# Windowed attention, compressed-key attention and a group-gated mixture of experts

A Trainium2 kernel in raw Bass, and a series of changes to it. Each change is traced through the code, then its result is given.

The kernel takes eight batches through two attentions (`a` 0 with a 250-wide causal window, `a` 1 over compressed keys) and then a mixture of experts, whose steps for earlier batches are interleaved with later attention. For each attention the tensor engine transposes split query and key stacks into PSUM banks that ScalarE and VectorE copy to `q_t` and `k_t`. A max pass (`max_unit`, `take_max`) runs `LEAD` steps ahead of the score pass; its row maxima are transposed through `dn`, copied by `copy_maxima`, and placed into `q_t` by DMA, so that each score matmul subtracts them. Exponentials go to eight `probs` slots, `weigh` accumulates four heads in `ot`, and `copy_outputs`, `outputs` and `normalise` finish each group of four heads. Counting semaphores, with each engine's own program order, order the engines and the sharing of the PSUM banks.

## The inputs

The reference program's inputs, by name, type and shape:

~~~text
L0_attn_query: float32 [8, 512, 256]
L0_attn_in_proj_w: float32 [768, 256]
L0_attn_out_proj_w: float32 [256, 256]
L0_ffn_Wq: float32 [256, 256]
L0_ffn_Wk_c: float32 [256, 64]
L0_ffn_Wv_c: float32 [256, 64]
L0_ffn_Wk: float32 [64, 256]
L0_ffn_Wv: float32 [64, 256]
L0_ffn_Wo: float32 [256, 256]
L0_ffn_W_shared_in: float32 [256, 1024]
L0_ffn_W_shared_out: float32 [512, 256]
L0_ffn_W1_shared: float32 [256, 1024]
L0_ffn_W2_experts: float32 [8, 512, 256]
L0_ffn_Wg_gate: float32 [256, 2]
L0_ffn_We_gate: float32 [256, 8]
L0_ffn_group_bias: float32 [2]
L0_ffn_expert_bias: float32 [8]
L0_ffn_norm1_w: float32 [256]
L0_ffn_norm2_w: float32 [256]
~~~

## The kernel

This version passes the check below. Parts that the changes do not touch are left out, as marked.

~~~python
import numpy as np
import concourse.bass as bass
from concourse import mybir
from contextlib import ExitStack
F32 = mybir.dt.float32
F32R = mybir.dt.float32r
BF16 = mybir.dt.bfloat16
I32 = mybir.dt.int32
ALU = mybir.AluOpType
ACT = mybir.ActivationFunctionType
AX = mybir.AxisListType
P = 128
B, T, E = 8, 512, 256
H, D = 16, 16
NT = T // P
NC = E // P
CONTEXT = 250
BACK = 3
DC = E // 4
HID = 512
NH = HID // P
NG, NE, EPG = 2, 8, 4
LN_EPS, RMS_EPS = 1e-5, 1e-6
SK = 64
MROW = 3 * D
GH = 4
NGR = H // GH
UNITS = GH * NT
PSLOTS = 8
VW = 32
MASKED = -1e38
OUTS = NT + NT * NE // 2
LEAD = 28
ALL = NGR * UNITS
def spread(steps, first, last):
    return [first + s * (last - first) // (steps - 1) for s in range(steps)]
LAST_STACKS_AT = 6 - LEAD
ROWS_FROM, LOGITS_AT = 2 - LEAD, 7 - LEAD
QUIET = [g * UNITS + n for g in range(NGR) for n in (2, 5, 8, 12)]
HIDDEN_AT = spread(8 * NH - len(QUIET), 10 - LEAD, -1) + QUIET
OUT_FIRST, OUT_BESIDE = range(0, 5), range(8, 15)
OUT_HEADS = {0: ((15,), (16,), (17,), (18,), (19,)), 1: ((), (5,), (6,), (7,), ())}
OUT_AT = spread(len(OUT_BESIDE) * NH - len(QUIET), 1 - LEAD, -1) + QUIET
ACT_LAG, DVE_LAG = 1, 2
GATES_FROM = LOGITS_AT + 2
GATE_EXPS_AT = (GATES_FROM + 6, GATES_FROM + 12)
SOURCE_STEPS = 6
SOURCE_FROM = 36
ROWS_AT = 2
RSQRT_MAGIC = float(0x5F3759DF)
def build(nc, x, in_w, out_w, wq, wkc, wvc, wk, wv, wo, w_si, w_so, w1, w2, wgg, weg,
          g_bias, e_bias, n1w, n2w, rope, out):
    ctx = ExitStack()
    with ctx:
        def sb(name, shape, dt=F32):
            return ctx.enter_context(nc.sbuf_tensor(name, shape, dt))
        def sem(name):
            return ctx.enter_context(nc.semaphore(name))
        ident = sb("ident", [P, P])
        identb = sb("identb", [P, P], BF16)
        mask_kq = sb("mask_kq", [P, BACK * P], BF16)
        mask_qk = sb("mask_qk", [P, BACK * P], BF16)
        lower = sb("lower", [P, EPG, EPG])
        rope_cos = sb("rope_cos", [P, 2, NT, D])
        rope_sin = sb("rope_sin", [P, 2, NT, D])
        win_t = sb("win_t", [P, NC, 3 * E])
        wout_t = sb("wout_t", [P, NC, E])
        wq_s = sb("wq_s", [P, NC, E])
# ... lines 69 to 71 left out
        wup_s = sb("wup_s", [P, 2, NC, 2 * HID])
        wso_s = sb("wso_s", [P, NH, E])
        w2_s = sb("w2_s", [P, NH, NE, E])
        wgate_s = sb("wgate_s", [P, NC, NG + NE])
        bias_s = sb("bias_s", [P, NG + NE])
# ... lines 77 to 85 left out
        v_s = sb("v_s", [P, NT, H, VW])
        negmax = sb("negmax", [P, 2, NT, GH])
        m_split = sb("m_split", [P, 2, NT, 2, 2, 2], F32R)
        m_t = sb("m_t", [8, T])
        probs = sb("probs", [P, PSLOTS, T])
        w_raw = probs[:, 0:4, :].rearrange("p s (r e) -> p (s r) e", e=E)
        o_t = sb("o_t", [P, T])
        den = sb("den", [P, NT, GH])
        o_s = sb("o_s", [P, NT, E])
        x1 = sb("x1", [P, NT, E])
# ... lines 96 to 100 left out
        sg = sb("sg", [P, T])
        h_t = sb("h_t", [P, 2, NH, T])
        acc = sb("acc", [P, NT, E])
        stats = sb("stats", [P, NT, 6])
# ... lines 105 to 128 left out
        def bank(name):
            return ctx.enter_context(nc.psum_tensor(name, [P, T], F32))
        st = [bank("st0"), bank("st1")]
        sm = [bank("sm0"), bank("sm1")]
        ot = bank("ot")
        dn = bank("dn")
        fb = [bank("fb0"), bank("fb1")]
        pair = [dn, ot]
        tri = [st[0], st[1], sm[0]]
        vb = sm[1]
        s_w = sem("weights_loaded")
# ... lines 140 to 161 left out
        s_sp, N_SP = sem("stack_transposes_done"), 8 * NT
        s_sa, N_SA = sem("stacks_copied_by_act"), 4 * NT
        s_sd, N_SD = sem("stacks_copied_by_dve"), 4 * NT
        s_sm, N_SM = sem("max_scores_done"), 2 * NGR * UNITS
        s_mx, N_MX = sem("max_taken"), 2 * NGR * UNITS
        s_ms, N_MS = sem("max_split"), 2 * NGR
        s_mp, N_MP = sem("max_transposed"), 2 * NGR
        s_mc, N_MC = sem("max_rows_copied"), 2 * NGR
        s_mr, N_MR = [sem("max_rows_placed0"), sem("max_rows_placed1")], 2 * 64 * NGR // 2
        s_st, N_ST = sem("scores_done"), 2 * NGR * UNITS
        s_ex, N_EX = sem("exps_done"), 2 * NGR * UNITS
        s_pv, N_PV = sem("values_weighed"), 2 * NGR * NT
        s_oc, N_OC = sem("outputs_copied"), 2 * NGR
        s_op, N_OP = sem("outputs_transposed"), 2 * NGR
        s_on, N_ON = sem("outputs_normalised"), 2 * NGR
        s_pj, N_PJ = sem("attention_projected"), 4
        s_pr, N_PR = sem("projection_read"), 2
        s_res = sem("first_residual_added")
        s_gl, s_gr = sem("gate_logits_done"), sem("gate_logits_read")
        s_ge, N_GE = sem("gate_exponents_ready"), 2
        s_gx, N_GX = sem("gate_exps_done"), 2
        s_up, N_UP = sem("gated_half_projected"), 2 * NH
        s_ub, N_UB = sem("other_half_projected"), 2 * NH
        s_th, N_TH = sem("tanh_ready"), 2 * NH
        s_sg, N_SG = sem("gated_half_done"), 2 * NH
        s_ht, N_HT = sem("hidden_ready"), 2 * NH
        s_eo, N_EO = sem("expert_out_done"), OUTS
        s_er, N_ER = sem("expert_out_read"), OUTS
        s_xk, s_xf = sem("x1_kept"), sem("x1_kept_free")
        s_y = sem("y_ready")
        s_yfree = sem("y_stored_or_first_free")
        x_v = x.rearrange("b (t p) e -> b p t e", p=P)
        out_v = out.rearrange("b (t p) e -> b p t e", p=P)
        def qcols(j, a):
            return (j * P, min(T, (j + BACK) * P)) if a == 0 else (0, T)
        def kcols(t, a):
            return (max(0, (t + 1 - BACK) * P), (t + 1) * P) if a == 0 else (0, T)
        def stack_bank(a, t, k):
            return ot if (a, t, k) == (0, NT - 1, 2) else tri[(4 * t + k) % 3]
        block = ctx.enter_context(nc.Block())
        @block.sync
        def _(sp):
            loads = [
                (w_raw[:, 0:6, :], in_w.rearrange("(r p) e -> p r e", p=P)),
                (w_raw[:, 6:8, :], out_w.rearrange("(r p) e -> p r e", p=P)),
                (rope_cos[:, :, :, :], rope[0]),
                (rope_sin[:, :, :, :], rope[1]),
                (wq_s[:, :, :], wq.rearrange("(c p) e -> p c e", p=P)),
                (wc_s[:, :, 0:DC], wkc.rearrange("(c p) e -> p c e", p=P)),
                (wc_s[:, :, DC:2 * DC], wvc.rearrange("(c p) e -> p c e", p=P)),
                (wkv_s[0:DC, :], wk),
                (wkv_s[DC:2 * DC, :], wv),
                (wo_s[:, :, :], wo.rearrange("(c p) e -> p c e", p=P)),
                (wgate_s[:, :, 0:NG], wgg.rearrange("(c p) e -> p c e", p=P)),
                (wgate_s[:, :, NG:NG + NE], weg.rearrange("(c p) e -> p c e", p=P)),
                (bias_s[:, 0:NG], g_bias.rearrange("(o n) -> o n", o=1).to_broadcast([P, NG])),
                (bias_s[:, NG:NG + NE], e_bias.rearrange("(o n) -> o n", o=1).to_broadcast([P, NE])),
                (norm_w[:, 0, :], n1w.rearrange("(o n) -> o n", o=1).to_broadcast([P, E])),
                (norm_w[:, 1, :], n2w.rearrange("(o n) -> o n", o=1).to_broadcast([P, E])),
                (wup_s[:, 0, :, :], w_si.rearrange("(c p) n -> p c n", p=P)),
                (wup_s[:, 1, :, :], w1.rearrange("(c p) n -> p c n", p=P)),
                (wso_s[:, :, :], w_so.rearrange("(c p) e -> p c e", p=P)),
            ]
            sp.dma_start(x_s[:, :, :], x_v[0]).then_inc(s_x, 16)
# ... lines 226 to 229 left out
            def place_maxima(i, a):
                for g in range(NGR):
                    sp.wait_ge(s_mc, i * N_MC + a * NGR + g + 1)
                    for half in range(2):
                        for part in range(2):
                            r, m = SK * half + MROW + part, 4 * half + 2 * part
                            sp.dma_start(q_t[r:r + 1, 2 * g:2 * g + 2, :].bitcast(F32),
                                         m_t[m:m + 2, :]).then_inc(s_mr[g % 2], 16)
            def store(f):
                sp.wait_ge(s_y, f + 1)
                sp.dma_start(out_v[f], acc[:, :, :]).then_inc(s_yfree, 16)
            def keep_x1(f):
                sp.wait_ge(s_xf, f + 1)
                sp.wait_ge(s_res, f + 1)
                sp.dma_start(x1_kept[:, :, :], x1[:, :, :]).then_inc(s_xk, 16)
# ... lines 245 to 263 left out
        N_LOADS = 19 + NE
        @block.gpsimd
        def _(pool):
            g = nc.gpsimd
            g.memset(ident[:, :], 0.0).then_inc(s_pool, 1)
            g.memset(identb[:, :], 0.0).then_inc(s_pool, 1)
            g.memset(mask_kq[:, :], 0.0).then_inc(s_pool, 1)
            g.memset(mask_qk[:, :], 0.0).then_inc(s_pool, 1)
            g.memset(lower[:, :, :], 1.0).then_inc(s_pool, 1)
            pool.wait_ge(s_pool, 5)
            for m in (ident, identb):
                g.affine_select(out=m[:, :], in_=m[:, :], compare_op=ALU.not_equal, fill=1.0, base=0,
                                pattern=[[-1, P]], channel_multiplier=1).then_inc(s_const, 1)
            g.affine_select(out=mask_kq[:, :], in_=mask_kq[:, :], compare_op=ALU.is_ge, fill=MASKED, base=0,
                            pattern=[[1, BACK * P]], channel_multiplier=-1).then_inc(s_pool, 1)
            g.affine_select(out=mask_qk[:, :], in_=mask_qk[:, :], compare_op=ALU.is_ge, fill=MASKED,
                            base=(BACK - 1) * P, pattern=[[-1, BACK * P]], channel_multiplier=1).then_inc(s_pool, 1)
            pool.wait_ge(s_pool, 7)
            g.affine_select(out=mask_kq[:, :], in_=mask_kq[:, :], compare_op=ALU.is_ge, fill=MASKED,
                            base=CONTEXT - 1, pattern=[[-1, BACK * P]], channel_multiplier=1).then_inc(s_const, 1)
            g.affine_select(out=mask_qk[:, :], in_=mask_qk[:, :], compare_op=ALU.is_ge, fill=MASKED,
                            base=CONTEXT - 1 - (BACK - 1) * P, pattern=[[1, BACK * P]],
                            channel_multiplier=-1).then_inc(s_const, 1)
            g.affine_select(out=lower[:, :, :], in_=lower[:, :, :], compare_op=ALU.is_ge, fill=0.0, base=-1,
                            pattern=[[1, EPG], [-1, EPG]], channel_multiplier=0).then_inc(s_const, 1)
            def low_parts(i, a):
                for t in range(NT):
                    n, bf = a * NT + t, t % 2
                    pool.wait_ge(s_hi, i * N_HI + n + 1)
                    hi = stack[:, bf].bitcast(F32)
                    g.tensor_tensor(stack[:, bf, 0:H, 2 * D:3 * D], rot[:, bf, 0:H], hi[:, 0:H, 0:D], ALU.subtract)
                    g.tensor_tensor(stack[:, bf, H:2 * H, D:2 * D], rot[:, bf, H:2 * H], hi[:, H:2 * H, 0:D],
                                    ALU.subtract).then_inc(s_lo, 1)
            low_parts(0, 0)
            low_parts(0, 1)
            with pool.Fori(1, B) as i:
                low_parts(i, 0)
                low_parts(i, 1)
        @block.scalar
        def _(act):
            def copy(dst, src):
                return nc.scalar.activation(dst, src, ACT.Copy)
            def split_high(i, a):
                for t in range(NT):
                    n, bf = a * NT + t, t % 2
                    act.wait_ge(s_v, i * N_V + n + 1)
                    copy(v_s[:, t, :, 0:D], vb[:, 0:E].rearrange("p (h d) -> p h d", h=H)).then_inc(s_vc, 1)
                    act.wait_ge(s_rot, i * N_ROT + n + 1)
                    if t >= 2:
                        act.wait_ge(s_sp, i * N_SP + a * 16 + 4 * (t - 1))
                    for src, dst in ((rot[:, bf, 0:H], stack[:, bf, 0:H, 0:2 * D].rearrange("p h (r d) -> p h r d", r=2)),
                                     (rot[:, bf, H:2 * H],
                                      stack[:, bf, H:2 * H, :].rearrange("p h (r d) -> p h r d", r=2)[:, :, :, 0:D])):
                        last = copy(dst, src.rearrange("p h (o d) -> p h o d", o=1).to_broadcast([P, H, 2, D]))
                    last.then_inc(s_hi, 1)
                    if 1 <= t < NT - 1:
                        copy_stacks(i, a, t - 1)
                copy_stacks(i, a, NT - 2)
                if a == 1:
                    copy_stacks(i, a, NT - 1)
            def copy_stacks(i, a, t):
                for k, dst in ((0, q_t), (2, k_t)):
                    act.wait_ge(s_sp, i * N_SP + a * 16 + 4 * t + k + 1)
                    copy(dst[:, 0:4, t * P:(t + 1) * P],
                         stack_bank(a, t, k)[:, :].rearrange("p (b q) -> p b q", b=4)).then_inc(s_sa, 1)
            def copy_maxima(i, a, g):
                act.wait_ge(s_mp, i * N_MP + a * NGR + g + 1)
                copy(m_t[:, :], dn[0:8, :]).then_inc(s_mc, 1)
            def copy_outputs(i, a, g):
                act.wait_ge(s_pv, i * N_PV + (a * NGR + g + 1) * NT)
                copy(o_t[:, :], ot[:, :]).then_inc(s_oc, 1)
            def tanh(f, n):
                act.wait_ge(s_up, f * N_UP + n + 1)
                if n >= 1:
                    act.wait_ge(s_sg, f * N_SG + n)
                nc.scalar.activation(th[:, :], fb[0][:, :], ACT.Tanh, scale=0.5).then_inc(s_th, 1)
            def gate_exp(f, k):
                act.wait_ge(s_ge, f * N_GE + k + 1)
                src, dst = ((gabs[:, :], gexp[:, :]), (esub[:, :, :], eexp[:, :, :]))[k]
                nc.scalar.activation(dst, src, ACT.Exp).then_inc(s_gx, 1)
            def attention(i, f, a):
                for m in range(-LEAD, ALL):
                    if a == 0 and m == LAST_STACKS_AT:
                        copy_stacks(i, a, NT - 1)
                    if m >= 0:
                        g, n = divmod(m, UNITS)
                        if n == 1 and g >= 1:
                            copy_outputs(i, a, g - 1)
                        u = a * ALL + m
                        lo, hi = qcols(n // GH, a)
                        act.wait_ge(s_st, i * N_ST + u + 1)
                        if m >= PSLOTS:
                            act.wait_ge(s_pv, i * N_PV + (u - PSLOTS) // GH + 1)
                        nc.scalar.activation(probs[:, n % PSLOTS, 0:hi - lo], st[n % 2][:, 0:hi - lo], ACT.Exp,
                                             scale=float(D) ** -0.5).then_inc(s_ex, 1)
                    if (m + LEAD) % UNITS == ROWS_AT + ACT_LAG and UNITS < m + LEAD < ALL + UNITS:
                        copy_maxima(i, a, (m + LEAD) // UNITS - 1)
                    if f is not None and a == 0:
                        if m == ROWS_FROM:
                            copy_expert_rows(f)
                        if m in GATE_EXPS_AT:
                            gate_exp(f, GATE_EXPS_AT.index(m))
                        for n in range(2 * NH):
                            if HIDDEN_AT[4 * n + 1] + ACT_LAG == m:
                                tanh(f, n)
                copy_outputs(i, a, NGR - 1)
            def copy_rows(i, n):
                for c in range(NC):
                    act.wait_ge(s_tp, i * N_TP + n * NC + c + 1)
                    copy(xn_t[:, c, :], pair[c][:, :]).then_inc(s_tc, 1)
            def copy_expert_rows(f):
                for c in range(NC):
                    act.wait_ge(s_fp, f * N_FP + c + 1)
                    copy(xn_t[:, c, :], fb[c][:, :]).then_inc(s_fc, 1)
# ... lines 378 to 388 left out
            for r in range(8):
                act.wait_ge(s_wt, r + 1)
                dst = win_t[:, :, r * P:(r + 1) * P] if r < 6 else wout_t[:, :, (r - 6) * P:(r - 5) * P]
                copy(dst, tri[r % 3][:, 0:NC * P].rearrange("p (c q) -> p c q", c=NC)).then_inc(s_wc, 1)
            act.wait_ge(s_fill, 2)
            batch(0, None)
# ... lines 395 to 397 left out
            for k in range(2):
                gate_exp(B - 1, k)
            for n in range(2 * NH):
                tanh(B - 1, n)
        @block.tensor
        def _(pe):
            mm = nc.tensor.matmul
            def transpose_rows(src, banks, signal):
                for c in range(NC):
                    for t in range(NT):
                        last = nc.tensor.transpose(banks[c][:, t * P:(t + 1) * P], src[:, t, c * P:(c + 1) * P], ident[:, :])
                    last.then_inc(signal, 1)
            def project_rows(dst, w, src_t, t):
                for c in range(NC):
                    last = mm(dst, src_t[:, c, t * P:(t + 1) * P], w[:, c, :], start=(c == 0), stop=(c == NC - 1))
                return last
            def stacks(i, a, t):
                pe.wait_ge(s_lo, i * N_LO + a * NT + t + 1)
                for k in range(4):
                    before = 4 * t + k - 3
                    if before >= 0:
                        read = a * 8 + before // 2 + 1
                        if before % 2 == 0:
                            pe.wait_ge(s_sa, i * N_SA + read)
                        else:
                            pe.wait_ge(s_sd, i * N_SD + read)
                    for b in range(4):
                        pr = 2 * (4 * k + b)
                        last = nc.tensor.transpose(
                            stack_bank(a, t, k)[:, b * P:(b + 1) * P],
                            stack[:, t % 2, pr:pr + 2, :].bitcast(F32).rearrange("p h s -> p (h s)"), ident[:, :])
                    last.then_inc(s_sp, 1)
            def max_unit(i, a, g, n):
                t, h = n // GH, g * GH + n % GH
                u = (a * NGR + g) * UNITS + n
                r, b = SK * (h % 2), h // 2
                lo, hi = kcols(t, a)
                if n >= 2 or g >= 1:
                    pe.wait_ge(s_mx, i * N_MX + u - 1)
                last = mm(sm[n % 2][:, 0:hi - lo], q_t[r:r + MROW, b, t * P:(t + 1) * P], k_t[r:r + MROW, b, lo:hi],
                          start=True, stop=(a == 1))
                if a == 0:
                    last = mm(sm[n % 2][:, 0:hi - lo], identb[:, :], mask_qk[:, BACK * P - (hi - lo):BACK * P],
                              start=False, stop=True)
                last.then_inc(s_sm, 1)
            def max_rows(i, a, g):
                pe.wait_ge(s_ms, i * N_MS + a * NGR + g + 1)
                if g >= 2:
                    pe.wait_ge(s_on, i * N_ON + a * NGR + g - 1)
                for t in range(NT):
                    last = nc.tensor.transpose(
                        dn[0:8, t * P:(t + 1) * P],
                        m_split[:, g % 2, t].bitcast(F32).rearrange("p h j b -> p (h j b)"), ident[:, :])
                last.then_inc(s_mp, 1)
            def score_unit(i, a, g, n):
                j, h = n // GH, g * GH + n % GH
                u = (a * NGR + g) * UNITS + n
                r, b = SK * (h % 2), h // 2
                lo, hi = qcols(j, a)
                if n == 0:
                    pe.wait_ge(s_mr[g % 2], i * N_MR + 64 * (a * NGR // 2 + g // 2 + 1))
                if n >= 2 or g >= 1:
                    pe.wait_ge(s_ex, i * N_EX + u - 1)
                last = mm(st[n % 2][:, 0:hi - lo], k_t[r:r + SK, b, j * P:(j + 1) * P], q_t[r:r + SK, b, lo:hi],
                          start=True, stop=(a == 1))
                if a == 0:
                    last = mm(st[n % 2][:, 0:hi - lo], identb[:, :], mask_kq[:, 0:hi - lo], start=False, stop=True)
                last.then_inc(s_st, 1)
            def weigh(i, a, g, j):
                lo, hi = qcols(j, a)
                if j == 0 and g >= 1:
                    pe.wait_ge(s_oc, i * N_OC + a * NGR + g)
                for c in range(GH):
                    n = j * GH + c
                    pe.wait_ge(s_ex, i * N_EX + (a * NGR + g) * UNITS + n + 1)
                    last = mm(ot[VW * c:VW * (c + 1), lo:hi], v_s[:, j, g * GH + c, :], probs[:, n % PSLOTS, 0:hi - lo],
                              start=(j == 0), stop=(j == NT - 1), skip_group_check=True)
                last.then_inc(s_pv, 1)
            def outputs(i, a, g):
                pe.wait_ge(s_oc, i * N_OC + a * NGR + g + 1)
                last_rows = min(g + 1, NGR - 1)
                pe.wait_ge(s_mc, i * N_MC + a * NGR + last_rows + 1)
                if g == NGR - 1:
                    pe.wait_ge(s_on, i * N_ON + a * NGR + g)
                for t in range(NT):
                    last = nc.tensor.transpose(dn[:, t * P:(t + 1) * P], o_t[:, t * P:(t + 1) * P], ident[:, :])
                last.then_inc(s_op, 1)
            def hidden(f, s):
                n, half, c = s // 4, s // 2 % 2, s % 2
                u, m = n // NH, n % NH
                if s == 0:
                    pe.wait_ge(s_gr, f + 1)
                elif n >= 1 and c == 0 and half == 0:
                    pe.wait_ge(s_sg, f * N_SG + n)
                elif n >= 1 and c == 0 and half == 1:
                    pe.wait_ge(s_ht, f * N_HT + n)
                col = half * HID + m * P
# ... lines 495 to 497 left out
            def expert_out(f, q, m):
                if m == 0:
                    if q < 2:
                        pe.wait_ge(s_ht, f * N_HT + 2 * NH)
                    else:
                        pe.wait_ge(s_er, f * N_ER + q - 1)
                t, k = (q, None) if q < NT else divmod(q - NT, NE // 2)
                rows = slice(t * P, (t + 1) * P)
                if k is None:
                    last = mm(fb[q % 2][:, 0:E], h_t[:, 0, m, rows], wso_s[:, m, :], start=(m == 0), stop=(m == NH - 1))
                else:
                    last = mm(fb[q % 2][:, :], h_t[:, 1, m, rows],
                              w2_s[:, m, 2 * k:2 * k + 2, :].rearrange("p e n -> p (e n)"),
                              start=(m == 0), stop=(m == NH - 1))
                if m == NH - 1:
                    last.then_inc(s_eo, 1)
            def out_rows(f, q):
                for m in range(NH):
                    expert_out(f, q, m)
            def experts_rows(f, e):
                pe.wait_ge(s_x2, f + 1)
                if e is not None:
                    pe.wait_ge(s_er, (e + 1) * N_ER)
                transpose_rows(x2, fb, s_fp)
            def gate_logits(f):
                pe.wait_ge(s_fc, (f + 1) * N_FC)
                for t in range(NT):
                    last = project_rows(fb[0][:, t * 16:t * 16 + NG + NE], wgate_s, xn_t, t)
                last.then_inc(s_gl, 1)
            def attention(i, f, e, a):
                for m in range(-LEAD, ALL):
                    if a == 0 and m == LAST_STACKS_AT:
                        stacks(i, a, NT - 1)
                    if m + LEAD < UNITS and (m + LEAD) % GH == 0:
                        tiles = max(NT - 1, (m + LEAD) // GH + 1) if a == 0 else NT
                        pe.wait_ge(s_sa, i * N_SA + a * 8 + 2 * tiles)
                        pe.wait_ge(s_sd, i * N_SD + a * 8 + 2 * tiles)
                    if m + LEAD < ALL:
                        max_unit(i, a, *divmod(m + LEAD, UNITS))
                    if m >= 0:
                        g, n = divmod(m, UNITS)
                        if n == 0 and g >= 1:
                            weigh(i, a, g - 1, NT - 1)
                        score_unit(i, a, g, n)
                        if n % GH == 2 and n > GH:
                            weigh(i, a, g, n // GH - 1)
                        if n == 3 and g >= 1:
                            outputs(i, a, g - 1)
                    if (m + LEAD) % UNITS == ROWS_AT and UNITS < m + LEAD < ALL + UNITS:
                        max_rows(i, a, (m + LEAD) // UNITS - 1)
                    if f is not None and a == 0:
                        if m == ROWS_FROM:
                            experts_rows(f, e)
                        if m == LOGITS_AT:
                            gate_logits(f)
                        for s in range(8 * NH):
                            if HIDDEN_AT[s] == m:
                                hidden(f, s)
                    if f is not None and a == 1:
                        for s in range(len(OUT_AT)):
                            if OUT_AT[s] == m:
                                expert_out(f, OUT_BESIDE[s // NH], s % NH)
                weigh(i, a, NGR - 1, NT - 1)
                outputs(i, a, NGR - 1)
            def project_attention(i, a, w):
                pe.wait_ge(s_on, i * N_ON + (a + 1) * NGR)
                transpose_rows(o_s, pair, s_tp)
                pe.wait_ge(s_tc, i * N_TC + (2 + 2 * a) * NC)
                for m in range(2):
                    for t in (2 * m, 2 * m + 1):
                        last = project_rows(st[m][:, (t % 2) * E:(t % 2 + 1) * E], w, xn_t, t)
                    last.then_inc(s_pj, 1)
            def heads(i, a, f):
                def beside(t):
                    if f is not None:
                        for q in OUT_HEADS[a][t]:
                            out_rows(f, q)
                for t in range(NT):
                    if t >= 2:
                        pe.wait_ge(s_rp, i * N_RP + a * NT + t - 1)
                    if a == 0:
                        project_rows(pair[t % 2][:, :], win_t[:, :, 0:2 * E], xn_t, t).then_inc(s_qk, 1)
                    else:
                        project_rows(pair[t % 2][:, 0:E], wq_s, xn_t, t)
                        mm(pair[t % 2][:, E:2 * E], c_t[0:DC, t * P:(t + 1) * P], wkv_s[0:DC, :],
# ... lines 583 to 585 left out
                    if a == 0:
                        project_rows(vb[:, 0:E], win_t[:, :, 2 * E:3 * E], xn_t, t).then_inc(s_v, 1)
                    else:
                        mm(vb[:, 0:E], c_t[DC:2 * DC, t * P:(t + 1) * P], wkv_s[DC:2 * DC, :],
                           start=True, stop=True).then_inc(s_v, 1)
# ... lines 591 to 621 left out
            for r in range(8):
                if r >= 3:
                    pe.wait_ge(s_wc, r - 2)
                for c in range(NC):
                    last = nc.tensor.transpose(tri[r % 3][:, c * P:(c + 1) * P], w_raw[:, r, c * P:(c + 1) * P], ident[:, :])
                last.then_inc(s_wt, 1)
            pe.wait_ge(s_wc, 8)
            batch(0, None, None)
            batch(1, 0, None)
            with pe.Fori(2, B) as i:
                batch(i, i - 1, i - 2)
            for q in sum(OUT_HEADS[0], ()):
                out_rows(B - 2, q)
            experts_rows(B - 1, B - 2)
            gate_logits(B - 1)
            for s in range(8 * NH):
                hidden(B - 1, s)
            for q in range(OUTS):
                out_rows(B - 1, q)
        @block.vector
        def _(dve):
            v = nc.vector
            steps = [0]
            def done(ins):
                ins.then_inc(s_dve, 1)
                steps[0] += 1
                dve.wait_ge(s_dve, steps[0])
            def count_anew():
                dve.sem_clear(s_dve)
                steps[0] = 0
            def signal(ins):
                ins.then_inc(s_dve, 1)
                steps[0] += 1
            def settle():
                dve.wait_ge(s_dve, steps[0])
            def run(steps_of):
                for _ in steps_of:
                    pass
            def moments(rows):
                for t in range(NT):
                    signal(v.bn_stats(stats[:, t, :], rows(t)))
                    yield
                settle()
                for t in range(NT):
                    last = v.bn_aggr(mv[:, t, :], stats[:, t, :])
                signal(last)
                yield
# ... lines 669 to 685 left out
            def layer_scale():
                settle()
                signal(v.tensor_scalar(var[:, :], mv[:, :, 1], LN_EPS, None, ALU.add))
                yield
                yield from inverse_root()
            def rms_scale():
                settle()
                signal(v.tensor_tensor(nt1[:, :], mv[:, :, 0], mv[:, :, 0], ALU.mult))
                yield
                settle()
                signal(v.scalar_tensor_tensor(var[:, :], nt1[:, :], RMS_EPS, mv[:, :, 1], ALU.add, ALU.add))
                yield
                yield from inverse_root()
            def centre(dst, rows, t):
                settle()
                return v.tensor_scalar(dst, rows, mv[:, t, 0:1], rstd[:, t:t + 1], ALU.subtract, ALU.mult)
            def weight(rows, t, norm):
                settle()
                return v.scalar_tensor_tensor(rows, rows, rstd[:, t:t + 1], norm_w[:, norm, :], ALU.mult, ALU.mult)
            def rotate(i, a, t):
                bf, n = t % 2, a * NT + t
                dve.wait_ge(s_qk, i * N_QK + n + 1)
                if t >= 2:
                    dve.wait_ge(s_lo, i * N_LO + n - 1)
                if t >= 1:
                    dve.wait_ge(s_rot, i * N_ROT + n)
                src = pair[t % 2][:, :].rearrange("p (h d) -> p h d", d=D)
                pairs = pair[t % 2][:, :].rearrange("p (h f o) -> p h f o", f=D // 2, o=2)
                cross = rot_b[:, :, :].rearrange("p h (f o) -> p h f o", o=2)
                sin = rope_sin[:, a, t].rearrange("p (o f) -> p o f", o=2)
                v.tensor_tensor(rot[:, bf], src, rope_cos[:, a, t:t + 1, :].to_broadcast([P, 2 * H, D]), ALU.mult)
                for o in range(2):
                    last = v.tensor_tensor(cross[:, :, :, o], pairs[:, :, :, 1 - o],
                                           sin[:, o:o + 1, :].to_broadcast([P, 2 * H, D // 2]), ALU.mult)
                last.then_inc(s_rp, 1)
                dve.wait_ge(s_rp, i * N_RP + n + 1)
                v.tensor_tensor(rot[:, bf], rot[:, bf], rot_b[:, :, :], ALU.add).then_inc(s_rot, 1)
            def copy_stacks(i, a, t):
                for k, dst in ((1, q_t), (3, k_t)):
                    dve.wait_ge(s_sp, i * N_SP + a * 16 + 4 * t + k + 1)
                    v.tensor_copy(dst[:, 4:8, t * P:(t + 1) * P],
                                  stack_bank(a, t, k)[:, :].rearrange("p (b q) -> p b q", b=4)).then_inc(s_sd, 1)
            def take_max(i, a, g, n):
                u = (a * NGR + g) * UNITS + n
                lo, hi = kcols(n // GH, a)
                dve.wait_ge(s_sm, i * N_SM + u + 1)
                return v.tensor_reduce(negmax[:, g % 2, n // GH, n % GH:n % GH + 1], sm[n % 2][:, 0:hi - lo], AX.X,
                                       ALU.max, negate=True).then_inc(s_mx, 1)
            def split_max(i, a, g):
                dve.wait_ge(s_mx, i * N_MX + (a * NGR + g + 1) * UNITS)
                if g >= 2:
                    dve.wait_ge(s_mp, i * N_MP + a * NGR + g - 1)
                m = negmax[:, g % 2].rearrange("p t (b h) -> p t h b", b=2)
                hi = m_split[:, g % 2, :, :, 0, :]
                lo = m_split[:, g % 2, :, :, 1, :]
                done(v.tensor_copy(hi, m))
                v.tensor_tensor(lo, m, hi.bitcast(F32), ALU.subtract).then_inc(s_ms, 1)
            def normalise(i, a, g):
                dve.wait_ge(s_op, i * N_OP + a * NGR + g + 1)
                o = dn[:, :].rearrange("p (t h w) -> p t h w", t=NT, h=GH)
                done(v.reciprocal(den[:, :, :], o[:, :, :, D]))
                for t in range(NT):
                    last = v.tensor_tensor(
                        o_s[:, t, g * GH * D:(g + 1) * GH * D].rearrange("p (h d) -> p h d", h=GH), o[:, t, :, 0:D],
                        den[:, t].rearrange("p (h o) -> p h o", o=1).to_broadcast([P, GH, D]), ALU.mult)
                last.then_inc(s_on, 1)
            def heads(i, a, beside):
                rotate(i, a, 0)
                for t in range(NT):
                    if t + 1 < NT:
                        rotate(i, a, t + 1)
                    beside(t)
                    if t >= 1:
                        copy_stacks(i, a, t - 1)
                beside(NT)
                if a == 1:
                    copy_stacks(i, a, NT - 1)
            def attention(i, f, e, a, more):
                def beside():
                    if f is not None and a == 0:
                        yield from gates(f)
                    if e is not None and a == 0:
                        yield from finish(e)
                    if a == 1 and more:
                        yield from first_source(i + 1)
                others, begin = beside(), (GATES_FROM, SOURCE_FROM)[a]
                for m in range(-LEAD, ALL):
                    if a == 0 and m == LAST_STACKS_AT:
                        copy_stacks(i, a, NT - 1)
                    if m + LEAD < ALL:
                        take_max(i, a, *divmod(m + LEAD, UNITS))
                    if (m + LEAD) % UNITS == UNITS - 1 and m + LEAD < ALL:
                        split_max(i, a, (m + LEAD) // UNITS)
                    if m >= UNITS and m % UNITS == 4:
                        normalise(i, a, m // UNITS - 1)
                    if f is not None and a == 0:
                        for n in range(2 * NH):
                            if HIDDEN_AT[4 * n + 1] + DVE_LAG == m:
                                gated_half(f, n)
                            if HIDDEN_AT[4 * n + 3] + DVE_LAG == m:
                                hidden(f, n)
                    if f is not None and a == 1:
                        for k, q in enumerate(OUT_BESIDE):
                            if OUT_AT[NH * k + NH - 1] + DVE_LAG == m:
                                expert_out(f, q)
                    if m >= begin:
                        next(others, None)
                run(others)
                normalise(i, a, NGR - 1)
            def projected(t):
                return st[t // 2][:, (t % 2) * E:(t % 2 + 1) * E]
            def first_source(i):
                dve.wait_ge(s_x, i * 16 + 16)
                yield from moments(lambda t: x_s[:, t, :])
                yield from layer_scale()
                for t in range(NT):
                    last = centre(xa[:, t, :], x_s[:, t, :], t)
                    if t + 1 < NT:
                        yield
                last.then_inc(s_xa, 1)
            def gates(i):
# ... lines 807 to 828 left out
                settle()
                signal(v.tensor_reduce(emax[:, :], esel[:, :, :], AX.X, ALU.max))
                yield
                settle()
# ... lines 833 to 874 left out
            def gated_half(f, n):
                dve.wait_ge(s_th, f * N_TH + n + 1)
                if n >= 1:
                    dve.wait_ge(s_ht, f * N_HT + n)
                v.scalar_tensor_tensor(sg[:, :], th[:, :], 1.0, fb[0][:, :], ALU.add,
                                       ALU.mult).then_inc(s_sg, 1)
            def hidden(f, n):
                dve.wait_ge(s_sg, f * N_SG + n + 1)
                dve.wait_ge(s_ub, f * N_UB + n + 1)
                v.scalar_tensor_tensor(h_t[:, n // NH, n % NH, :], sg[:, :], 0.5, fb[1][:, :], ALU.mult,
                                       ALU.mult).then_inc(s_ht, 1)
            def expert_out(f, q):
                dve.wait_ge(s_eo, f * N_EO + q + 1)
                if q < NT:
                    if q == 0:
                        dve.wait_ge(s_yfree, 16 * (f + 1))
                    v.tensor_tensor(acc[:, q, :], fb[q % 2][:, 0:E], x2[:, q, :], ALU.add).then_inc(s_er, 1)
                    return
                if q == NT:
                    settle()
# ... lines 895 to 925 left out
            def expert_source(f):
                yield from moments(lambda t: x2[:, t, :])
                yield from rms_scale()
                for t in range(NT):
                    last = weight(x2[:, t, :], t, 0)
                    if t + 1 < NT:
                        yield
                last.then_inc(s_x2, 1)
            def out_now(f, outs):
                if f is not None:
                    for q in outs:
                        expert_out(f, q)
            def batch(i, f, e, more):
                source = expert_source(f) if f is not None else iter(())
                def beside_first(t):
                    out_now(e, OUT_HEADS[0][t])
                    for _ in range(SOURCE_STEPS):
                        next(source, None)
                def beside_second(t):
                    out_now(f, OUT_HEADS[1][t])
                heads(i, 0, beside_first)
                run(source)
# ... lines 948 to 993 left out
            batch(B - 1, B - 2, B - 3, False)
            out_now(B - 2, sum(OUT_HEADS[0], ()))
            run(finish(B - 2))
            run(expert_source(B - 1))
            run(gates(B - 1))
            for n in range(2 * NH):
                gated_half(B - 1, n)
                hidden(B - 1, n)
            out_now(B - 1, range(OUTS))
            run(finish(B - 1))
def rope_tables():
    ts = np.arange(T, dtype=np.float32)[:, None]
    ds = np.arange(D // 2, dtype=np.float32)
    out = np.zeros((2, 2, T, D), np.float32)
    for a, freqs in enumerate((np.exp(ds * np.float32(-np.log(10000.0) * 2.0 / D)),
                               np.float32(1.0) / np.float32(10000.0) ** (np.arange(0, D, 2, dtype=np.float32) / D))):
        angle = ts * freqs.astype(np.float32)[None, :]
        out[a, 0] = np.repeat(np.cos(angle), 2, axis=1)
        out[a, 1] = np.concatenate([-np.sin(angle), np.sin(angle)], axis=1)
    return np.ascontiguousarray(out.reshape(2, 2, NT, P, D).transpose(1, 3, 0, 2, 4))
_INS = ["L0_attn_query", "L0_attn_in_proj_w", "L0_attn_out_proj_w", "L0_ffn_Wq", "L0_ffn_Wk_c", "L0_ffn_Wv_c",
        "L0_ffn_Wk", "L0_ffn_Wv", "L0_ffn_Wo", "L0_ffn_W_shared_in", "L0_ffn_W_shared_out", "L0_ffn_W1_shared",
        "L0_ffn_W2_experts", "L0_ffn_Wg_gate", "L0_ffn_We_gate", "L0_ffn_group_bias", "L0_ffn_expert_bias",
        "L0_ffn_norm1_w", "L0_ffn_norm2_w"]
def kernel(**inputs):
# ... lines 1019 to 1023 left out
    args = [nc.dram_tensor(n, a.shape, mybir.dt.from_np(a.dtype), kind="ExternalInput").ap() for n, a in arrays.items()]
    out = nc.dram_tensor("out_0", (B, T, E), F32, kind="ExternalOutput").ap()
    build(nc, *args, out)
    r = run_bass_kernel_spmd(nc, [arrays], core_ids=[0])
    return r.results[0]["out_0"]
~~~

## The check

Each version is built for the chip and then run in the instruction-level simulator with its race detector on. The run must end, and the outputs must be finite and agree with the reference within bounds. A version can fail by a data race (a PSUM bank conflict among them), a semaphore race, a deadlock, NaN or inf, wrong values, a read of memory that it has not written, or a refusal by the build. The simulator fills memory that was never written with NaN and refuses most reads of bytes that still belong to an earlier tile.

## Change 1, to the kernel above

~~~diff
--- before.py
+++ after.py
@@ -30,17 +30,17 @@
 VW = 32
 MASKED = -1e38
 OUTS = NT + NT * NE // 2
-LEAD = 28
+LEAD = 24
 ALL = NGR * UNITS
 def spread(steps, first, last):
     return [first + s * (last - first) // (steps - 1) for s in range(steps)]
 LAST_STACKS_AT = 6 - LEAD
-ROWS_FROM, LOGITS_AT = 2 - LEAD, 7 - LEAD
-QUIET = [g * UNITS + n for g in range(NGR) for n in (2, 5, 8, 12)]
-HIDDEN_AT = spread(8 * NH - len(QUIET), 10 - LEAD, -1) + QUIET
+ROWS_FROM, LOGITS_AT = -LEAD, 4 - LEAD
+LEAD_STEPS, LEAD_OUT_STEPS = 8, 8
+HIDDEN_AT = spread(LEAD_STEPS, 6 - LEAD, -1) + spread(8 * NH - LEAD_STEPS, 0, ALL - 4)
 OUT_FIRST, OUT_BESIDE = range(0, 5), range(8, 15)
-OUT_HEADS = {0: ((15,), (16,), (17,), (18,), (19,)), 1: ((), (5,), (6,), (7,), ())}
-OUT_AT = spread(len(OUT_BESIDE) * NH - len(QUIET), 1 - LEAD, -1) + QUIET
+OUT_HEADS = {0: ((15,), (16,), (17,), (18,), (19,)), 1: ((5,), (6,), (7,), (), ())}
+OUT_AT = spread(LEAD_OUT_STEPS, 1 - LEAD, -1) + spread(len(OUT_BESIDE) * NH - LEAD_OUT_STEPS, 0, ALL - 4)
 ACT_LAG, DVE_LAG = 1, 2
 GATES_FROM = LOGITS_AT + 2
 GATE_EXPS_AT = (GATES_FROM + 6, GATES_FROM + 12)
@@ -347,7 +347,7 @@
                         copy_stacks(i, a, NT - 1)
                     if m >= 0:
                         g, n = divmod(m, UNITS)
-                        if n == 1 and g >= 1:
+                        if n == 2 and g >= 1:
                             copy_outputs(i, a, g - 1)
                         u = a * ALL + m
                         lo, hi = qcols(n // GH, a)
@@ -424,7 +424,7 @@
                     for b in range(4):
                         pr = 2 * (4 * k + b)
                         last = nc.tensor.transpose(
-                            stack_bank(a, t, k)[:, b * P:(b + 1) * P],
+                            tri[(4 * t + k) % 3][:, b * P:(b + 1) * P],
                             stack[:, t % 2, pr:pr + 2, :].bitcast(F32).rearrange("p h s -> p (h s)"), ident[:, :])
                     last.then_inc(s_sp, 1)
             def max_unit(i, a, g, n):
@@ -541,7 +541,7 @@
                         score_unit(i, a, g, n)
                         if n % GH == 2 and n > GH:
                             weigh(i, a, g, n // GH - 1)
-                        if n == 3 and g >= 1:
+                        if n == 4 and g >= 1:
                             outputs(i, a, g - 1)
                     if (m + LEAD) % UNITS == ROWS_AT and UNITS < m + LEAD < ALL + UNITS:
                         max_rows(i, a, (m + LEAD) // UNITS - 1)
@@ -776,7 +776,7 @@
                         take_max(i, a, *divmod(m + LEAD, UNITS))
                     if (m + LEAD) % UNITS == UNITS - 1 and m + LEAD < ALL:
                         split_max(i, a, (m + LEAD) // UNITS)
-                    if m >= UNITS and m % UNITS == 4:
+                    if m >= UNITS and m % UNITS == 6:
                         normalise(i, a, m // UNITS - 1)
                     if f is not None and a == 0:
                         for n in range(2 * NH):
~~~

This change shortens `LEAD`, respreads the hidden and expert-output steps, delays `copy_outputs`, `outputs` and `normalise`, and has `stacks` write `tri` directly. Two things are to be checked: whether `max_rows` and `outputs` still take turns on `dn` behind `s_mc` and `s_on`, and whether each bank that `stacks` writes is the one that both `copy_stacks` functions read.

Counting within one attention, `max_rows` runs at steps -6, 10, 26 and 42, and `outputs` at 20, 36, 52 and after the loop. `outputs` 0, 1 and 2 wait for `s_mc` 2, 3 and 4; `max_rows` 2 and 3 wait for `s_on` 1 and 2; the last `outputs` waits for `s_on` 3. The turns on `dn` hold.

For `a` 0, tile 3, `k` 2, `stacks` now writes `tri[(4 * t + k) % 3]`; 14 % 3 is 2, so `sm[0]`. It is issued at `LAST_STACKS_AT`, behind max units 0 to 5. Unit 4 left scores in `sm[0]`, and `take_max` reads 256 columns of them. Unit 5 waited for `s_mx` 4, which covers units 0 to 3, and ahead of the `k` 2 transposes `stacks` adds only waits for `s_lo` 4, `s_sd` 5 and 6, and `s_sa` 6. The fifth `s_mx` is first awaited by unit 6, issued after them. Nothing orders the transposes against that read of `sm[0]`.

A second fault is that ScalarE still reads `ot` through `stack_bank`; that shows only in the final values, so the race comes first.

Verdict: it fails with a data race.

Result: the version failed with a data race.

~~~text
PsumBankConflict: PSUM bank conflict (core 0): DVE READ(sm0) and the earlier PE WRITE(sm0) both use PSUM bank 2, partitions 0-31, and nothing orders them: the earlier instruction is PE instruction #112 and engine DVE is only synchronized with PE instructions through #98. Two engines may not access one 2048-byte PSUM bank within the same 32-partition quadrant at the same time, reads included and whether or not their bytes overlap (here partitions 0-127 on PE and 0-127 on DVE): the bank is one single-ported RAM per partition and the hardware does not arbitrate. On trn2 the NEFF runs to completion and NRT reports TRAINIUM_NC_ERROR_TYPE_PSUM_COLLISION (NRT_EXEC_COMPLETED_WITH_ERR, code 1004), a colliding read can return corrupted data and a colliding Activation or DVE write is mostly dropped; measured for every pairing of a PE write, an Activation read or write and a DVE read or write in one block, clean across quadrants and across banks. Order the two with a semaphore wait, or put them on different banks. (neuron-cc's scheduler fences such pairs, in a pass concourse does not run; Tile serializes the accesses to each PSUM bank.)
[cut]
~~~

## Change 2, to the kernel above

~~~diff
--- before.py
+++ after.py
@@ -30,17 +30,17 @@
 VW = 32
 MASKED = -1e38
 OUTS = NT + NT * NE // 2
-LEAD = 28
+LEAD = 24
 ALL = NGR * UNITS
 def spread(steps, first, last):
     return [first + s * (last - first) // (steps - 1) for s in range(steps)]
 LAST_STACKS_AT = 6 - LEAD
-ROWS_FROM, LOGITS_AT = 2 - LEAD, 7 - LEAD
-QUIET = [g * UNITS + n for g in range(NGR) for n in (2, 5, 8, 12)]
-HIDDEN_AT = spread(8 * NH - len(QUIET), 10 - LEAD, -1) + QUIET
+ROWS_FROM, LOGITS_AT = -LEAD, 4 - LEAD
+LEAD_STEPS, LEAD_OUT_STEPS = 8, 8
+HIDDEN_AT = spread(LEAD_STEPS, 6 - LEAD, -1) + spread(8 * NH - LEAD_STEPS, 0, ALL - 4)
 OUT_FIRST, OUT_BESIDE = range(0, 5), range(8, 15)
-OUT_HEADS = {0: ((15,), (16,), (17,), (18,), (19,)), 1: ((), (5,), (6,), (7,), ())}
-OUT_AT = spread(len(OUT_BESIDE) * NH - len(QUIET), 1 - LEAD, -1) + QUIET
+OUT_HEADS = {0: ((15,), (16,), (17,), (18,), (19,)), 1: ((5,), (6,), (7,), (), ())}
+OUT_AT = spread(LEAD_OUT_STEPS, 1 - LEAD, -1) + spread(len(OUT_BESIDE) * NH - LEAD_OUT_STEPS, 0, ALL - 4)
 ACT_LAG, DVE_LAG = 1, 2
 GATES_FROM = LOGITS_AT + 2
 GATE_EXPS_AT = (GATES_FROM + 6, GATES_FROM + 12)
@@ -196,8 +196,6 @@
             return (j * P, min(T, (j + BACK) * P)) if a == 0 else (0, T)
         def kcols(t, a):
             return (max(0, (t + 1 - BACK) * P), (t + 1) * P) if a == 0 else (0, T)
-        def stack_bank(a, t, k):
-            return ot if (a, t, k) == (0, NT - 1, 2) else tri[(4 * t + k) % 3]
         block = ctx.enter_context(nc.Block())
         @block.sync
         def _(sp):
@@ -319,13 +317,12 @@
                     if 1 <= t < NT - 1:
                         copy_stacks(i, a, t - 1)
                 copy_stacks(i, a, NT - 2)
-                if a == 1:
-                    copy_stacks(i, a, NT - 1)
+                copy_stacks(i, a, NT - 1)
             def copy_stacks(i, a, t):
                 for k, dst in ((0, q_t), (2, k_t)):
                     act.wait_ge(s_sp, i * N_SP + a * 16 + 4 * t + k + 1)
                     copy(dst[:, 0:4, t * P:(t + 1) * P],
-                         stack_bank(a, t, k)[:, :].rearrange("p (b q) -> p b q", b=4)).then_inc(s_sa, 1)
+                         tri[(4 * t + k) % 3][:, :].rearrange("p (b q) -> p b q", b=4)).then_inc(s_sa, 1)
             def copy_maxima(i, a, g):
                 act.wait_ge(s_mp, i * N_MP + a * NGR + g + 1)
                 copy(m_t[:, :], dn[0:8, :]).then_inc(s_mc, 1)
@@ -343,11 +340,9 @@
                 nc.scalar.activation(dst, src, ACT.Exp).then_inc(s_gx, 1)
             def attention(i, f, a):
                 for m in range(-LEAD, ALL):
-                    if a == 0 and m == LAST_STACKS_AT:
-                        copy_stacks(i, a, NT - 1)
                     if m >= 0:
                         g, n = divmod(m, UNITS)
-                        if n == 1 and g >= 1:
+                        if n == 2 and g >= 1:
                             copy_outputs(i, a, g - 1)
                         u = a * ALL + m
                         lo, hi = qcols(n // GH, a)
@@ -424,7 +419,7 @@
                     for b in range(4):
                         pr = 2 * (4 * k + b)
                         last = nc.tensor.transpose(
-                            stack_bank(a, t, k)[:, b * P:(b + 1) * P],
+                            tri[(4 * t + k) % 3][:, b * P:(b + 1) * P],
                             stack[:, t % 2, pr:pr + 2, :].bitcast(F32).rearrange("p h s -> p (h s)"), ident[:, :])
                     last.then_inc(s_sp, 1)
             def max_unit(i, a, g, n):
@@ -529,9 +524,9 @@
                     if a == 0 and m == LAST_STACKS_AT:
                         stacks(i, a, NT - 1)
                     if m + LEAD < UNITS and (m + LEAD) % GH == 0:
-                        tiles = max(NT - 1, (m + LEAD) // GH + 1) if a == 0 else NT
-                        pe.wait_ge(s_sa, i * N_SA + a * 8 + 2 * tiles)
-                        pe.wait_ge(s_sd, i * N_SD + a * 8 + 2 * tiles)
+                        t = (m + LEAD) // GH if a == 0 else NT - 1
+                        pe.wait_ge(s_sa, i * N_SA + a * 8 + 2 * (t + 1))
+                        pe.wait_ge(s_sd, i * N_SD + a * 8 + 2 * (t + 1))
                     if m + LEAD < ALL:
                         max_unit(i, a, *divmod(m + LEAD, UNITS))
                     if m >= 0:
@@ -541,7 +536,7 @@
                         score_unit(i, a, g, n)
                         if n % GH == 2 and n > GH:
                             weigh(i, a, g, n // GH - 1)
-                        if n == 3 and g >= 1:
+                        if n == 4 and g >= 1:
                             outputs(i, a, g - 1)
                     if (m + LEAD) % UNITS == ROWS_AT and UNITS < m + LEAD < ALL + UNITS:
                         max_rows(i, a, (m + LEAD) // UNITS - 1)
@@ -724,7 +719,7 @@
                 for k, dst in ((1, q_t), (3, k_t)):
                     dve.wait_ge(s_sp, i * N_SP + a * 16 + 4 * t + k + 1)
                     v.tensor_copy(dst[:, 4:8, t * P:(t + 1) * P],
-                                  stack_bank(a, t, k)[:, :].rearrange("p (b q) -> p b q", b=4)).then_inc(s_sd, 1)
+                                  tri[(4 * t + k) % 3][:, :].rearrange("p (b q) -> p b q", b=4)).then_inc(s_sd, 1)
             def take_max(i, a, g, n):
                 u = (a * NGR + g) * UNITS + n
                 lo, hi = kcols(n // GH, a)
@@ -776,7 +771,7 @@
                         take_max(i, a, *divmod(m + LEAD, UNITS))
                     if (m + LEAD) % UNITS == UNITS - 1 and m + LEAD < ALL:
                         split_max(i, a, (m + LEAD) // UNITS)
-                    if m >= UNITS and m % UNITS == 4:
+                    if m >= UNITS and m % UNITS == 6:
                         normalise(i, a, m // UNITS - 1)
                     if f is not None and a == 0:
                         for n in range(2 * NH):
~~~

This change shortens `LEAD`, reschedules the side work, removes `stack_bank`, moves the scalar engine's last stack copy into `split_high`, and waits tile by tile. Two things are to be checked: whether each stack in `sm[0]` is copied before `max_unit` writes there, and whether the `s_sp` that `split_high` awaits is reached without needing the later `copy_expert_rows`.

Stacks with `(4 * t + k) % 3` equal to 2 lie in `sm[0]`, among them tile 2, `k` 3 (11 % 3). VectorE's copy of it is the sixth `s_sd`, at two per tile. Of `s_sd`, `stacks` for tile 2 waits for 3 and 4 only. At step -24 `t` is 0, so the tensor engine waits for `s_sa` 2 and `s_sd` 2. `max_unit` 0 has no `s_mx` wait and writes columns 0 to 127 of `sm[0]`, while `v.tensor_copy` reads all 512. Increments five and six of `s_sd` are awaited by nobody before that write, so scores can replace key columns not yet copied.

For the second place, `split_high` waits for `s_sp` of tile 3, which `stacks` raises at `LAST_STACKS_AT`, step -18. With an `f`, `gate_logits` at step -20 waits for `s_fc`, raised by `copy_expert_rows` in ScalarE's `attention`, behind `split_high`. That circle is a second fault, but `batch(0, None)` has no `f`, and the race strikes in that batch.

Verdict: it fails with a data race.

Result: the version failed with a data race.

~~~text
PsumBankConflict: PSUM bank conflict (core 0): DVE READ(sm0) and the earlier PE WRITE(sm0) both use PSUM bank 2, partitions 0-31, and nothing orders them: the earlier instruction is PE instruction #90 and engine DVE is only synchronized with PE instructions through #88. Two engines may not access one 2048-byte PSUM bank within the same 32-partition quadrant at the same time, reads included and whether or not their bytes overlap (here partitions 0-127 on PE and 0-127 on DVE): the bank is one single-ported RAM per partition and the hardware does not arbitrate. On trn2 the NEFF runs to completion and NRT reports TRAINIUM_NC_ERROR_TYPE_PSUM_COLLISION (NRT_EXEC_COMPLETED_WITH_ERR, code 1004), a colliding read can return corrupted data and a colliding Activation or DVE write is mostly dropped; measured for every pairing of a PE write, an Activation read or write and a DVE read or write in one block, clean across quadrants and across banks. Order the two with a semaphore wait, or put them on different banks. (neuron-cc's scheduler fences such pairs, in a pass concourse does not run; Tile serializes the accesses to each PSUM bank.)
[cut]
~~~

## Change 3, to the kernel above

This one passes the check and is taken as given; a later change starts from it.

~~~diff
--- before.py
+++ after.py
@@ -724,7 +724,7 @@
                 for k, dst in ((1, q_t), (3, k_t)):
                     dve.wait_ge(s_sp, i * N_SP + a * 16 + 4 * t + k + 1)
                     v.tensor_copy(dst[:, 4:8, t * P:(t + 1) * P],
-                                  stack_bank(a, t, k)[:, :].rearrange("p (b q) -> p b q", b=4)).then_inc(s_sd, 1)
+                                  tri[(4 * t + k) % 3][:, :].rearrange("p (b q) -> p b q", b=4)).then_inc(s_sd, 1)
             def take_max(i, a, g, n):
                 u = (a * NGR + g) * UNITS + n
                 lo, hi = kcols(n // GH, a)
@@ -776,7 +776,7 @@
                         take_max(i, a, *divmod(m + LEAD, UNITS))
                     if (m + LEAD) % UNITS == UNITS - 1 and m + LEAD < ALL:
                         split_max(i, a, (m + LEAD) // UNITS)
-                    if m >= UNITS and m % UNITS == 4:
+                    if m >= UNITS and m % UNITS == 6:
                         normalise(i, a, m // UNITS - 1)
                     if f is not None and a == 0:
                         for n in range(2 * NH):
~~~

## Change 4, to the kernel above

~~~diff
--- before.py
+++ after.py
@@ -541,7 +541,7 @@
                         score_unit(i, a, g, n)
                         if n % GH == 2 and n > GH:
                             weigh(i, a, g, n // GH - 1)
-                        if n == 3 and g >= 1:
+                        if n == 4 and g >= 1:
                             outputs(i, a, g - 1)
                     if (m + LEAD) % UNITS == ROWS_AT and UNITS < m + LEAD < ALL + UNITS:
                         max_rows(i, a, (m + LEAD) // UNITS - 1)
~~~

This change issues the tensor engine's `outputs` for the previous head group one step later. Two things are to be checked: whether `o_t` keeps the previous group's values until `outputs` has read them, and whether `s_op` still reaches `normalise` in an order that lets every wait on `s_on`, `s_mx` and `s_mc` be met.

`o_t` is written only by `copy_outputs`, which for group `g` waits for `s_pv` at `(a * NGR + g + 1) * NT`. Its last increment comes from `weigh` of tile 3, issued at `n` 0 of the next group. `outputs` for `g - 1` now stands at `n` 4 of group `g`, twelve steps earlier. The Trainium skill ("TensorE: Matmul & The Clock Gate") says matmuls start and complete in program order, and a transpose is one, so `o_t` has been read before that `s_pv` arrives.

At step 20 the tensor engine issues `max_unit` 48, `score_unit` 20 and `outputs` 0. `max_unit` 48 needs `s_mx` 47, filled by VectorE's step 18. `outputs` 0 needs `s_oc` 1 and `s_mc` 2, from ScalarE's steps 17 and 7. VectorE at step 20 takes unit 48, then `normalise` waits for `s_op` 1, which follows. `max_rows` 2 comes at step 22 and finds `s_on` 1; `max_unit` 50 before it needs `s_mx` 49, raised ahead of `normalise`. `copy_maxima` 2 at step 23 then raises `s_mc` 3 for `outputs` 1 at step 36.

Verdict: it passes the check.

Result: the version passed the check.

## Change 5, on top of change 3

This one passes the check and is taken as given; a later change starts from it.

~~~diff
--- before.py
+++ after.py
@@ -724,7 +724,7 @@
                 for k, dst in ((1, q_t), (3, k_t)):
                     dve.wait_ge(s_sp, i * N_SP + a * 16 + 4 * t + k + 1)
                     v.tensor_copy(dst[:, 4:8, t * P:(t + 1) * P],
-                                  tri[(4 * t + k) % 3][:, :].rearrange("p (b q) -> p b q", b=4)).then_inc(s_sd, 1)
+                                  stack_bank(a, t, k)[:, :].rearrange("p (b q) -> p b q", b=4)).then_inc(s_sd, 1)
             def take_max(i, a, g, n):
                 u = (a * NGR + g) * UNITS + n
                 lo, hi = kcols(n // GH, a)
~~~

## Change 6, to the kernel above

~~~diff
--- before.py
+++ after.py
@@ -347,7 +347,7 @@
                         copy_stacks(i, a, NT - 1)
                     if m >= 0:
                         g, n = divmod(m, UNITS)
-                        if n == 1 and g >= 1:
+                        if n == 2 and g >= 1:
                             copy_outputs(i, a, g - 1)
                         u = a * ALL + m
                         lo, hi = qcols(n // GH, a)
~~~

This change moves the scalar engine's `copy_outputs` for the previous head group one step later, after one more exponential. Two things are to be checked: whether the exponentials placed before it depend on nothing that waits for its `s_oc`, and whether `ot` and `o_t` are each left unwritten until their previous contents have been read.

For group 1 the exponentials now ahead of `copy_outputs` are units 16 and 17. They wait for `s_st` 17 and 18 and, by `(u - PSLOTS) // GH + 1`, for `s_pv` 3, raised by `weigh` of tile 2 at the tensor engine's step 14. Their score units stand at steps 16 and 17 and wait for `s_ex` 15 and 16. The first waits for `s_oc` 1 are in `outputs` 0 at step 19 and `weigh` of group 1, tile 0, at step 22, behind both scores. `score_unit` 19 needs `s_ex` 18, which unit 17 completes ahead of the copy. `copy_outputs` itself needs `s_pv` 4, from step 16.

`ot` is next written by that `weigh` at step 22, whose `j == 0` branch waits for the copy's own `s_oc`. `o_t` is next written by `copy_outputs` 1, which waits for `s_pv` 8; the increment comes from a `weigh` at step 32, issued after `outputs` 0. By the Trainium skill's TensorE page matmuls complete in program order, so the transposes of `o_t` finish before that. Later groups repeat this sixteen steps on.

Verdict: it passes the check.

Result: the version passed the check.

## Change 7, on top of change 5

~~~diff
--- before.py
+++ after.py
@@ -30,17 +30,17 @@
 VW = 32
 MASKED = -1e38
 OUTS = NT + NT * NE // 2
-LEAD = 28
+LEAD = 24
 ALL = NGR * UNITS
 def spread(steps, first, last):
     return [first + s * (last - first) // (steps - 1) for s in range(steps)]
 LAST_STACKS_AT = 6 - LEAD
-ROWS_FROM, LOGITS_AT = 2 - LEAD, 7 - LEAD
-QUIET = [g * UNITS + n for g in range(NGR) for n in (2, 5, 8, 12)]
-HIDDEN_AT = spread(8 * NH - len(QUIET), 10 - LEAD, -1) + QUIET
+ROWS_FROM, LOGITS_AT = -LEAD, 4 - LEAD
+LEAD_STEPS, LEAD_OUT_STEPS = 8, 8
+HIDDEN_AT = spread(LEAD_STEPS, 6 - LEAD, -1) + spread(8 * NH - LEAD_STEPS, 0, ALL - 4)
 OUT_FIRST, OUT_BESIDE = range(0, 5), range(8, 15)
-OUT_HEADS = {0: ((15,), (16,), (17,), (18,), (19,)), 1: ((), (5,), (6,), (7,), ())}
-OUT_AT = spread(len(OUT_BESIDE) * NH - len(QUIET), 1 - LEAD, -1) + QUIET
+OUT_HEADS = {0: ((15,), (16,), (17,), (18,), (19,)), 1: ((5,), (6,), (7,), (), ())}
+OUT_AT = spread(LEAD_OUT_STEPS, 1 - LEAD, -1) + spread(len(OUT_BESIDE) * NH - LEAD_OUT_STEPS, 0, ALL - 4)
 ACT_LAG, DVE_LAG = 1, 2
 GATES_FROM = LOGITS_AT + 2
 GATE_EXPS_AT = (GATES_FROM + 6, GATES_FROM + 12)
@@ -319,8 +319,7 @@
                     if 1 <= t < NT - 1:
                         copy_stacks(i, a, t - 1)
                 copy_stacks(i, a, NT - 2)
-                if a == 1:
-                    copy_stacks(i, a, NT - 1)
+                copy_stacks(i, a, NT - 1)
             def copy_stacks(i, a, t):
                 for k, dst in ((0, q_t), (2, k_t)):
                     act.wait_ge(s_sp, i * N_SP + a * 16 + 4 * t + k + 1)
@@ -347,7 +346,7 @@
                         copy_stacks(i, a, NT - 1)
                     if m >= 0:
                         g, n = divmod(m, UNITS)
-                        if n == 1 and g >= 1:
+                        if n == 2 and g >= 1:
                             copy_outputs(i, a, g - 1)
                         u = a * ALL + m
                         lo, hi = qcols(n // GH, a)
@@ -541,7 +540,7 @@
                         score_unit(i, a, g, n)
                         if n % GH == 2 and n > GH:
                             weigh(i, a, g, n // GH - 1)
-                        if n == 3 and g >= 1:
+                        if n == 4 and g >= 1:
                             outputs(i, a, g - 1)
                     if (m + LEAD) % UNITS == ROWS_AT and UNITS < m + LEAD < ALL + UNITS:
                         max_rows(i, a, (m + LEAD) // UNITS - 1)
~~~

This change shortens `LEAD`, respreads the hidden and expert-output steps, delays `copy_outputs` and `outputs`, and makes the last `copy_stacks` in `split_high` unconditional. Two things are to be checked: whether the `s_sp` awaited in `split_high` is reached without needing later scalar-engine work such as `copy_expert_rows`, and whether `s_sa` rises by exactly `N_SA` per batch.

`split_high` now waits for `s_sp` 13 and 15 of `a` 0, raised by `stacks` at `LAST_STACKS_AT`, step -18. In `batch(0, None)` nothing on the way needs later ScalarE work, so both are reached. With an `f`, `gate_logits` at step -20 waits for `s_fc`, raised by `copy_expert_rows` in ScalarE's `attention`. That follows `split_high`. ScalarE would hold for `s_sp` and the tensor engine for `s_fc`: a circle, but only from batch 1.

`split_high` raises `s_sa` eight times per attention, and for `a` 0 `attention` still calls `copy_stacks(i, a, NT - 1)`, adding two: 18 against `N_SA` 16. In batch 0 the first `k` 0 copy makes `s_sa` 7, which releases the `k` 3 transposes into `tri[15 % 3]`, `st[0]`. The repeated `k` 0 copy reads `st[0]` again, waiting only for `s_sp` 13. ScalarE has awaited no more than 15, the `k` 2 transposes, while `k` 3 raises 16. Read and write of `st[0]` are unordered, and `q_t` can receive key columns. This meets batch 0, before the circle.

Verdict: it fails with a data race.

Result: the version failed with a data race.

~~~text
PsumBankConflict: PSUM bank conflict (core 0): Activation READ(st0) and the earlier PE WRITE(st0) both use PSUM bank 0, partitions 0-31, and nothing orders them: the earlier instruction is PE instruction #116 and engine Activation is only synchronized with PE instructions through #112. Two engines may not access one 2048-byte PSUM bank within the same 32-partition quadrant at the same time, reads included and whether or not their bytes overlap (here partitions 0-127 on PE and 0-127 on Activation): the bank is one single-ported RAM per partition and the hardware does not arbitrate. On trn2 the NEFF runs to completion and NRT reports TRAINIUM_NC_ERROR_TYPE_PSUM_COLLISION (NRT_EXEC_COMPLETED_WITH_ERR, code 1004), a colliding read can return corrupted data and a colliding Activation or DVE write is mostly dropped; measured for every pairing of a PE write, an Activation read or write and a DVE read or write in one block, clean across quadrants and across banks. Order the two with a semaphore wait, or put them on different banks. (neuron-cc's scheduler fences such pairs, in a pass concourse does not run; Tile serializes the accesses to each PSUM bank.)
[cut]
~~~
